# A change to a kernel

A Trainium2 kernel in raw Bass. Each change is traced through the code before it is run; then its result is given, and at the end why.

## The inputs

The reference program's inputs, by name, type and shape:

~~~text
x: float32 [128, 64, 128]
ctx_1024: float32 [128, 64, 128]
L0_attn_Wq: float32 [128, 128]
L0_attn_bq: float32 [128]
L0_attn_Wk: float32 [128, 128]
L0_attn_bk: float32 [128]
L0_attn_Wv: float32 [128, 128]
L0_attn_bv: float32 [128]
L0_ffn_gate_W: float32 [8, 128]
L0_ffn_w1_e: float32 [8, 128, 512]
L0_ffn_w3_e: float32 [8, 128, 512]
L0_ffn_w2_e: float32 [8, 512, 128]
L0_ffn_w1_s: float32 [8, 128, 64]
L0_ffn_w3_s: float32 [8, 128, 64]
L0_ffn_w2_s: float32 [8, 64, 128]
~~~

## The kernel

This version passes the check below. Parts that the changes do not touch are left out, as marked.

~~~python
from contextlib import ExitStack
import concourse.bass as bass
from concourse import mybir
F32 = mybir.dt.float32
F32R = mybir.dt.float32r
BF16 = mybir.dt.bfloat16
I32 = mybir.dt.int32
U32 = mybir.dt.uint32
ACT = mybir.ActivationFunctionType
ALU = mybir.AluOpType
AX = mybir.AxisListType
ds = bass.ds
P = 128
B, S, D = 128, 64, 128
T = B * S
GT = 4
GN = GT * P
# ... lines 18 to 20 left out
E, F, K = 8, 512, 2
FC = F // P
NS, FS = 8, 64
SHARED = E
NB = T * K // P + E
EPS = 1e-5
Q_SCALE = float(D) ** -0.5
X_SCALE = 1.0 / S
ALPHA = 0.5
assert NS * FS == F and 2 * FC == E and NB % 4 == 0 and NG % 2 == 0 and NT <= 256 and 2 * P <= 256 and NB <= 256
class Done:
    def __init__(self, engine, sem, before=0):
        self.engine, self.sem, self.before, self.n = engine, sem, before, 0
# ... lines 34 to 41 left out
class Turns:
    def __init__(self, engine, sem, name, first):
        self.engine, self.sem, self.count = engine, sem, engine.alloc_register(name)
        engine.reg_mov(self.count, first)
    def wait(self, value):
        if isinstance(value, int):
# ... lines 48 to 55 left out
def decoder(nc, x, xT, ctx, ctxT, wqT, bq, wkT, bk, wvT, bv, gwT_in, w1_e, w3_e, w2_e, w1_s, w3_s, w2_s, out):
    stack = ExitStack()
    with stack:
        def sb(name, shape, dt=F32):
            return stack.enter_context(nc.sbuf_tensor(name, shape, dt))
# ... lines 61 to 65 left out
        bank = [*low, kv_bank[:, 0, :], kv_bank[:, 1, :], *high]
# ... lines 67 to 69 left out
        x2_rows = nc.dram_tensor("x2_rows", (T, D), F32, kind="Internal").ap()
        x2T_cols = nc.dram_tensor("x2T_cols", (D, T), F32, kind="Internal").ap()
        y_rows = nc.dram_tensor("y_rows", (T * K + NB * P, D), F32, kind="Internal").ap()
# ... lines 73 to 77 left out
        ident = sb("ident", [P, P])
# ... lines 79 to 81 left out
        src_tab = sb("src_tab", [P, NB], U32)
        dst_tab = sb("dst_tab", [P, NB], U32)
        w_at = sb("w_at", [P, NB], I32)
# ... lines 85 to 90 left out
        iota_blk = sb("iota_blk", [P, NB], BF16)
        first_slot = sb("first_slot", [P, NB])
        unused_row = sb("unused_row", [P, NB])
        pair_code = sb("pair_code", [P, NT * K], I32)
        attention(nc, sem, bank, locals())
        x2_all = sb("x2_all", [P, NT, D])
# ... lines 97 to 99 left out
def attention(nc, sem, bank, m):
# ... lines 101 to 107 left out
    w_hi, w_lo, w2, ident = m["w_hi"], m["w_lo"], m["w2"], m["ident"]
    top_v, top_i, minus_half = m["top_v"], m["top_i"], m["minus_half"]
    stack = ExitStack()
    with stack:
        def sb(name, shape, dt=F32):
            return stack.enter_context(nc.sbuf_tensor(name, shape, dt))
# ... lines 114 to 117 left out
        wT = sb("wT", [P, 3, D])
        gwT = sb("gwT", [P, E])
        bq_two = sb("bq_two", [2, GT * D])
        bq_hi = sb("bq_hi", [2, GT * D], F32R)
        bq_lo = sb("bq_lo", [2, GT * D])
        bq_hl = sb("bq_hl", [P, GT * D], F32R)
# ... lines 124 to 128 left out
        x_res = pair("x_res", [P, GT, D])
        c_in = pair("c_in", [P, GT, D])
# ... lines 131 to 133 left out
        eq = sb("eq", [P, GT, D])
# ... lines 135 to 138 left out
        v = pair("v", [P, GT, D])
        sc_a = sb("sc_a", [P, GT, P])
        sc_x = sb("sc_x", [P, GT, P])
        y1 = sb("y1", [P, GT, D])
        y2 = sb("y2", [P, GT, D])
        x1 = pair("x1_", [P, GT, D])
        x2 = pair("x2_", [P, GT, D])
# ... lines 146 to 164 left out
        y_ok, st_ok, mv_ok, ve_ok, rs_ok, moved_ok, xn_ok = (
            sems(f"{n}1 {n}2") for n in ("y_ok", "st_ok", "mv_ok", "ve_ok", "rs_ok", "moved_ok", "xn_ok"))
# ... lines 167 to 171 left out
        def later(g, n):
            return not isinstance(g, int) or g >= n
        def steps(engine, step, first, stages, split=None):
# ... lines 175 to 195 left out
        def _(sp):
# ... lines 197 to 199 left out
            def step(at):
# ... lines 201 to 205 left out
                if now := at(1):
                    g, gj, gp = now
                    if later(g, 2):
                        sp.wait_ge(y_ok[0], g - 1)
# ... lines 210 to 244 left out
        def _(pool):
            c = Done(pool, consts)
            c.add(nc.gpsimd.memset(ident[:, :], 0.0))
# ... lines 248 to 259 left out
            c.add(nc.gpsimd.affine_select(out=ident[:, :], in_=ident[:, :], compare_op=ALU.not_equal, fill=1.0,
# ... lines 261 to 273 left out
            iota(iota_blk[:, :], [[1, NB]], 0, 0)
            iota(first_slot[:, :], [[P, NB]], 0, 0)
            iota(unused_row[:, :], [[P, NB]], T * K, 1)
# ... lines 277 to 291 left out
            def normalise(n, g, y, to, gp):
                nc.gpsimd.tensor_tensor(to[:, :, :], y[:, :, :], over(mv[n][gp][:, :, 0], D),
# ... lines 294 to 296 left out
                nc.gpsimd.tensor_tensor(to[:, :, :], to[:, :, :], over(rs[n][gp][:, :], D),
                                        ALU.mult).then_inc(xn_ok[n], 1)
            def first_norm(g, gj, gp):
                if later(g, 2):
                    pool.wait_ge(y_ok[1], g - 1)
# ... lines 302 to 321 left out
        def _(pe):
# ... lines 323 to 325 left out
            def transposes(b, of):
                for t in range(GT):
                    last = nc.tensor.transpose(bank[b][:, t * P:(t + 1) * P], of(t), ident[:, :])
# ... lines 329 to 361 left out
            def scores(g, gj, gp):
                pe.wait_ge(kn_ok, g + 1)
                pe.wait_ge(qT_ok, g + 1)
                if later(g, 1):
                    pe.wait_ge(y_ok[0], g)
# ... lines 367 to 371 left out
            def turn_x1(g, gj, gp):
                pe.wait_ge(xn_ok[0], g + 1)
                if later(g, 1):
                    pe.wait_ge(y_ok[1], g)
# ... lines 376 to 424 left out
        def _(act):
            act.dma_start(bq_two[:, :].rearrange("a (j d) -> a j d", j=GT),
                          bq.rearrange("(a b n) -> a b n", a=1, b=1).broadcast_to([2, GT, D])).then_inc(bias_in, 16)
# ... lines 428 to 430 left out
            nc.scalar.activation(bq_hi[:, :], bq_two[:, :], ACT.Copy).then_inc(bhi_ok, 1)
            def split_hi(n):
                act.wait_ge(w_ld[n % 2], 32 * (n // 2 + 1))
                nc.scalar.activation(w_hi[:, n, :, :], w_in[n % 2][:, :, :], ACT.Copy).then_inc(hi_ok, 1)
# ... lines 435 to 458 left out
            def take_qT(g, gj, gp):
# ... lines 460 to 462 left out
                nc.scalar.activation(qT[gp][:, :], bank[0][:, :], ACT.Copy).then_inc(qT_ok, 1)
            def take_v(g, gj, gp):
# ... lines 465 to 467 left out
                nc.scalar.activation(v[gp][:, :, :].rearrange("p t d -> p (t d)"), bank[0][:, :],
                                     ACT.Copy).then_inc(v_ok, 1)
            def take_x1T(g, gj, gp):
# ... lines 471 to 473 left out
                nc.scalar.activation(x1T[:, :], bank[6][:, :], ACT.Copy).then_inc(x1T_ok, 1)
            def cross_block(g, gj, gp):
# ... lines 476 to 478 left out
                for own in (slice(0, S), slice(S, P)):
                    last = nc.scalar.activation(sc_x[own, :, own], tiles(5)[own, :, own], ACT.Copy, scale=X_SCALE)
                last.then_inc(sx_ok, 1)
            def take_x2T(g, gj, gp):
# ... lines 483 to 485 left out
                nc.scalar.activation(x2T[gp][:, :], bank[7][:, :], ACT.Copy).then_inc(x2T_ok, 1)
# ... lines 487 to 506 left out
        def _(dve):
# ... lines 508 to 537 left out
            def add_1(g, gj, gp):
# ... lines 539 to 546 left out
                last.then_inc(y_ok[0], 1)
            def add_2(g, gj, gp):
# ... lines 549 to 551 left out
                nc.vector.tensor_tensor(y2[:, :, :], tiles(6), x1[gp][:, :, :], ALU.add).then_inc(y_ok[1], 1)
            def stats(n, y, g, gj, gp):
                dve.wait_ge(y_ok[n], g + 1)
# ... lines 555 to 633 left out
            nc.vector.tensor_scalar(bq_lo[:, :], bq_lo[:, :], ident[0:2, 1:2], None, ALU.mult).then_inc(blo_ok, 1)
            dve.wait_ge(blo_ok, 2)
            nc.vector.scalar_tensor_tensor(bq_hl[0:2, :], bq_hi[:, :].bitcast(F32), ident[0:2, 0:1], bq_lo[:, :],
# ... lines 637 to 641 left out
def routing(nc, sem, bank, m):
# ... lines 643 to 650 left out
    with stack:
        def sb(name, shape, dt=F32):
            return stack.enter_context(nc.sbuf_tensor(name, shape, dt))
# ... lines 654 to 660 left out
        both = sb("both", [P, NT, E], BF16)
# ... lines 662 to 675 left out
        own = [sb(f"own{n}", [P, NB]) for n in range(2)]
        oh_row = [sb(f"oh_row{n}", [P, P], BF16) for n in range(2 * OC)]
        oh_blk = [sb(f"oh_blk{n}", [P, NB], BF16) for n in range(2 * OC)]
        sg = [sb(f"sg{n}", [P, GN]) for n in range(2)]
        hT = [[sb(f"hT{n}_{c}", [P, GN]) for c in range(FC)] for n in range(2)]
        found = sb("found", [P, NB])
        found_i = sb("found_i", [P, NB], I32)
        place = sb("place", [P, NB])
        moved = sb("moved", [P, NB])
        at_i = sb("at_i", [P, NB], I32)
        at_t = sb("at_t", [P, NB], I32)
        at_p = sb("at_p", [P, NB], I32)
        x2T = sb("r_x2T", [P, GN])
        x_hi = [sb(f"r_x_hi{n}", [P, GN], F32R) for n in range(2)]
        x_lo = [sb(f"r_x_lo{n}", [P, GN], F32R) for n in range(2)]
        x_ld = sem("r_x_ld")
        all_ld = sem("r_all_ld")
        x_hi_ok = sem("r_x_hi_ok")
        x_lo_ok = sem("r_x_lo_ok")
        y_ps = sem("r_y_ps")
# ... lines 696 to 723 left out
        def _(sp):
            def step(g, par, known):
                if later(known, 1):
                    sp.wait_ge(x_lo_ok, g)
# ... lines 728 to 731 left out
        def _(pool):
            def x_low(g, par):
                pool.wait_ge(x_hi_ok, g + 1)
                nc.gpsimd.tensor_tensor(x_lo[par][:, :], x2T[:, :], x_hi[par][:, :].bitcast(F32),
                                        ALU.subtract).then_inc(x_lo_ok, 1)
# ... lines 737 to 744 left out
        def _(pe):
# ... lines 746 to 750 left out
            def up(to, k, c, par):
                w = slice(c * P, (c + 1) * P)
                nc.tensor.matmul(to, w_hi[:, SHARED, k, w], x_hi[par][:, :], start=True, stop=False)
                nc.tensor.matmul(to, w_hi[:, SHARED, k, w], x_lo[par][:, :], start=False, stop=False)
                return nc.tensor.matmul(to, w_lo[:, SHARED, k, w], x_hi[par][:, :], start=False, stop=True)
            def down(g, c, par, known):
# ... lines 757 to 759 left out
                for t in range(GT):
                    last = nc.tensor.matmul(bank[4 + par][:, t * D:(t + 1) * D], hT[par][c][:, t * P:(t + 1) * P],
                                            w2[:, SHARED, c * D:(c + 1) * D],
                                            start=(c == 0 and t == 0), stop=(c == FC - 1),
                                            skip_group_check=True)
                if c == FC - 1:
                    last.then_inc(y_ps, 1)
            def table_of(g, c, known):
                pe.wait_ge(oh_ok, (g - OG0) * FC + c + 1)
                for q in range(OC):
                    at = c % 2 * OC + q
                    last = nc.tensor.matmul(bank[6][:, 0:NB], oh_row[at][:, :], oh_blk[at][:, :],
                                            start=known == OG0 and c == 0 and q == 0, stop=True, skip_group_check=True)
                last.then_inc(oh_used, 1)
            def step(g, par, known):
                for c in range(FC):
                    n = g * FC + c
                    if c == 0:
                        pe.wait_ge(x_lo_ok, g + 1)
# ... lines 779 to 794 left out
        def _(act):
            act.wait_ge(exp_in, 1)
            nc.scalar.activation(e8[:, :, :], e8[:, :, :], ACT.Exp).then_inc(exp_ok, 1)
            def x_high(g, par):
                act.wait_ge(x_ld, 16 * (g + 1))
                nc.scalar.activation(x_hi[par][:, :], x2T[:, :], ACT.Copy).then_inc(x_hi_ok, 1)
            def step(g, par, known):
                for c in range(FC):
# ... lines 803 to 807 left out
                    if c == 1 and (known is None or known + 1 < NG):
                        x_high(g + 1, 1 - par)
            x_high(0, 0)
            groups(act, step)
        @block.vector
        def _(dve):
# ... lines 814 to 862 left out
                last.then_inc(oh_ok, 1)
            def look_back(n):
                if n == 0:
                    dve.wait_ge(oh_used, NK // OC)
                    c_.link(nc.vector.tensor_copy(found[:, :], bank[6][:, 0:NB]))
                    c_.link(nc.vector.tensor_scalar(found_i[:, :], found[:, :].bitcast(I32), 16, None,
                                                    ALU.logical_shift_right))
                    c_.link(nc.vector.tensor_copy(place[:, :], found_i[:, :]))
                if n == 1:
                    c_.link(nc.vector.tensor_scalar(place[:, :], place[:, :], float(-CODE_0), None, ALU.add))
                    c_.add(nc.vector.scalar_tensor_tensor(moved[:, :], place[:, :], 0.0, unused_row[:, :],
                                                          ALU.is_lt, ALU.mult))
                    c_.add(nc.vector.tensor_scalar(at_i[:, :], place[:, :], 0.0, None, ALU.max))
                if n == 2:
                    c_.wait()
                    c_.add(nc.vector.tensor_tensor(dst_tab[:, :], place[:, :], moved[:, :], ALU.max))
                    c_.add(nc.vector.tensor_scalar(at_t[:, :], at_i[:, :], shift + 1, shift,
                                                   ALU.logical_shift_right, ALU.logical_shift_left))
                    c_.add(nc.vector.tensor_scalar(at_p[:, :], at_i[:, :], P - 1, None, ALU.bitwise_and))
                if n == 3:
                    c_.wait()
                    c_.add(nc.vector.tensor_tensor(src_tab[:, :], at_t[:, :], at_p[:, :], ALU.add))
            def add_shared(g, par):
                dve.wait_ge(all_ld, 16 * (g + 1))
                dve.wait_ge(y_ps, g + 1)
                at = x2_all[:, ds(g * GT, GT), :].rearrange("p t d -> p (t d)")
                nc.vector.scalar_tensor_tensor(at, bank[4 + par][:, :], ALPHA / NS, at, ALU.mult,
                                               ALU.add).then_inc(added, 1)
            def aside(n):
                if n == 0:
                    dve.wait_ge(exp_ok, 1)
                    c_.add(nc.vector.reduce_sum(den[:, :], e8[:, :, :], AX.X))
                if n == 1:
                    c_.wait()
                    c_.add(nc.vector.reciprocal(rden[:, :], den[:, :]))
                    c_.add(nc.vector.memset(own[0][:, :], 0.0))
                if n == 2:
                    c_.wait()
                    for k in range(K):
                        c_.add(nc.vector.scalar_tensor_tensor(gates[:, k, :], rden[:, :], 1.0 - ALPHA, e8[:, :, k],
                                                              ALU.mult, ALU.mult))
                if n >= 1:
                    e = n - 1
                    c_.wait()
                    c_.add(nc.vector.scalar_tensor_tensor(own[(e + 1) % 2][:, :], first_slot[:, :], end[:, e:e + 1],
                                                          own[e % 2][:, :], ALU.is_ge, ALU.add))
            def step(g, par, known):
                for c in range(FC):
                    n = g * FC + c
                    if paired(known):
                        one_hots(g, c, known)
                    dve.wait_ge(sg_ok, n + 1)
                    dve.wait_ge(u_ps, n + 1)
                    if c == 0 and later(known, 2):
                        dve.wait_ge(y_ps, g - 1)
                    nc.vector.tensor_tensor(hT[par][c][:, :], sg[c % 2][:, :], bank[2 + c % 2][:, :],
                                            ALU.mult).then_inc(hT_ok, 1)
                    if known is not None and known < 2:
                        place_of(known * FC + c)
                    if c == 1 and later(known, 2):
                        add_shared(g - 2, par)
                    if known is not None and known == OG1:
                        look_back(c)
                    if known is not None and known >= NG - 2:
                        aside((known - NG + 2) * FC + c)
            groups(dve, step)
            c_.wait()
            c_.add(nc.vector.tensor_scalar(w_at[:, :], own[(E - 1) % 2][:, :], float(F), None, ALU.mult))
            for g in range(NG - 2, NG):
                add_shared(g, g % 2)
def experts(nc, sem, bank, m):
    w_hi, w_lo, w2, ident = m["w_hi"], m["w_lo"], m["w2"], m["ident"]
    src_tab, dst_tab, w_at = m["src_tab"], m["dst_tab"], m["w_at"]
    x2_rows, y_rows = m["x2_rows"], m["y_rows"]
    stack = ExitStack()
    with stack:
        def sb(name, shape, dt=F32):
            return stack.enter_context(nc.sbuf_tensor(name, shape, dt))
        R = 4
        src = [sb(f"src{n}", [P, 1], U32) for n in range(R)]
# ... lines 943 to 950 stand in the diff
        src_ok = sem("e_src_ok")
        gathered = [sem(f"e_gathered{n}") for n in range(R)]
        scattered = [sem(f"e_scattered{n}") for n in range(R)]
        xT_ps = sem("e_xT_ps")
        x_hi_ok = sem("e_x_hi_ok")
        x_lo_ok = sem("e_x_lo_ok")
        g_ps = sem("e_g_ps")
        u_ps = sem("e_u_ps")
        sg_ok = sem("e_sg_ok")
        h_ok = sem("e_h_ok")
        hT_ps = sem("e_hT_ps")
# ... lines 962 to 967 stand in the diff
                step(b, b // R, b % R)
            with engine.Fori(2, NB // R - 2) as j:
                for r in range(R):
                    step(j * R + r, j, r, inner=True)
            for b in range(NB - 2 * R, NB + 3):
                step(b, b // R, b % R)
        @block.gpsimd
        def _(pool):
            src_turn = Turns(pool, src_ok, "n_src", 2 * R + 5 + 1)
            y_turn = Turns(pool, y_ok, "n_y", 2 * R - 3 + 1)
            def gather(b, r):
                src_turn.wait(b + 1)
                nc.gpsimd.indirect_dma_start(xg[r][:, :], None, x2_rows,
                                             bass.IndirectOffsetOnAxis(src[r][:, 0:1], 0)
                                             ).then_inc(gathered[r], 16)
            def scatter(b, r):
                y_turn.wait(b + 1)
                nc.gpsimd.indirect_dma_start(y_rows, bass.IndirectOffsetOnAxis(dst[r][:, 0:1], 0),
                                             y[r][:, :], None).then_inc(scattered[r], 16)
            for b in range(5):
                gather(b, b % R)
            def step(b, j, r, inner=False):
                if inner or b >= 3:
                    scatter(b - 3, (r - 3) % R)
                if inner or b + 5 < NB:
                    gather(b + 5, (r + 5) % R)
            steps(pool, step)
            for n in range(R):
                pool.wait_ge(scattered[n], 16 * (NB // R))
        @block.tensor
        def _(pe):
            at_reg = [pe.alloc_register(f"w_at{n}") for n in range(2)]
            w2_at_reg = [pe.alloc_register(f"w2_at{n}") for n in range(2)]
            def look_up(b, par):
                pe.reg_load(at_reg[par], w_at[0:1, ds(b, 1)])
            def weights_at(regs, par):
                return pe.snap(regs[par], min_val=0, max_val=(E - 1) * F)
            def product(to, x, at):
                def columns(w):
                    return w[:, :, :, :].rearrange("p e k f -> p (e k f)")[:, ds(at, F)]
                nc.tensor.matmul(to, x[0], columns(w_hi), start=True, stop=False)
# ... lines 1009 to 1035 stand in the diff
                    pe.wait_ge(h_ok, b)
                    for c in range(FC):
                        last = nc.tensor.transpose(bank[4 + other][:, c * P:(c + 1) * P],
                                                   h[other][:, c * P:(c + 1) * P], ident[:, :])
                    last.then_inc(hT_ps, 1)
# ... lines 1041 to 1050 stand in the diff
                if inner or b < NB:
                    pe.reg_mov(w2_at_reg[par], at_reg[par])
# ... lines 1053 to 1072 stand in the diff
            steps(act, step)
        @block.vector
# ... lines 1075 to 1083 stand in the diff
            take_x(0, 0)
            stage(R, 0)
            take_x(1, 1)
            def step(b, j, r, inner=False):
# ... lines 1088 to 1105 stand in the diff
def combine(nc, sem, bank, m):
    x2_all, gates, minus_half, y_rows, out_rows = m["x2_all"], m["gates"], m["minus_half"], m["y_rows"], m["out_rows"]
    group_rows = m["group_rows"]
    stack = ExitStack()
    with stack:
        def sb(name, shape, dt=F32):
            return stack.enter_context(nc.sbuf_tensor(name, shape, dt))
        def pair(name, shape):
            return [sb(f"{name}{n}", shape) for n in range(2)]
        R = 4
        def ring(name, shape):
            return [sb(f"{name}{n}", shape) for n in range(R)]
        yk = ring("yk", [P, GT, K, D])
        z = ring("z", [P, GT, D])
        mv = ring("f_mv", [P, GT, 2])
        ve = ring("f_ve", [P, GT])
        rs = ring("f_rs", [P, GT])
        shift = ring("f_shift", [P, GT])
        first = pair("first", [P, GT, D])
        part = pair("part", [P, GT, D])
        st = pair("f_st", [P, GT, 6])
        res = pair("res", [P, GT, D])
        y_ld = [sem(f"f_y_ld{n}") for n in range(R)]
        stored = [sem(f"f_stored{n}") for n in range(2)]
        first_ok, part_ok, z_ok, st_ok, mv_ok, ve_ok, rs_ok, shift_ok, res_ok = (
            sem(f"f_{n}") for n in "first_ok part_ok z_ok st_ok mv_ok ve_ok rs_ok shift_ok res_ok".split())
        block = stack.enter_context(nc.Block())
        def groups(engine, step):
            for g in range(R):
                step(g, 0, g)
            with engine.Fori(1, NG // R) as j:
                for r in range(R):
                    step(j * R + r, j, r)
        def later(g, n):
            return not isinstance(g, int) or g >= n
        @block.sync
        def _(sp):
            def load(g, r):
                sp.dma_start(yk[r][:, :, :, :].rearrange("p t k d -> p (t k) d"),
                             y_rows[ds(g * GN * K, GN * K), :].rearrange("(n p) d -> p n d", p=P)
                             ).then_inc(y_ld[r], 16)
            def store(g, par):
                sp.wait_ge(res_ok, g + 1)
                sp.dma_start(group_rows(out_rows, g), res[par][:, :, :]).then_inc(stored[par], 16)
            LAG = R + 2
            for g in range(R):
                load(g, g)
            for g in range(R, 2 * R):
                sp.wait_ge(part_ok, g - R + 1)
                load(g, g % R)
                if g >= LAG:
                    store(g - LAG, (g - LAG) % 2)
            with sp.Fori(2, NG // R) as j:
                for r in range(R):
                    g = j * R + r
                    sp.wait_ge(part_ok, g - R + 1)
                    load(g, r)
                    store(g - LAG, (r - LAG) % 2)
            for g in range(NG - LAG, NG):
                store(g, g % 2)
            for n in range(2):
                sp.wait_ge(stored[n], 16 * (NG // 2))
        @block.scalar
        def _(act):
            def normalise(g, r):
                act.wait_ge(shift_ok, g + 1)
                if later(g, 2):
                    act.wait_ge(stored[r % 2], stores_before(g, r))
                for t in range(GT):
                    last = nc.scalar.activation(res[r % 2][:, t, :], z[r][:, t, :], ACT.Identity,
                                                bias=shift[r][:, t:t + 1], scale=rs[r][:, t:t + 1])
                last.then_inc(res_ok, 1)
            def stores_before(g, r):
                return 16 * (g // 2) if isinstance(g, int) else 8 * (g - r % 2)
            def step(g, j, r):
                act.wait_ge(y_ld[r], 16 * (j + 1))
                if later(g, 2):
                    act.wait_ge(part_ok, g - 1)
                for t in range(GT):
                    last = nc.scalar.activation(first[r % 2][:, t, :], yk[r][:, t, 0, :], ACT.Copy,
# ... lines 1186 to 1249 left out
def kernel(**inputs):
# ... lines 1251 to 1256 left out
    def laid_out(name):
        if name in _TOKENS_LAST:
            return inputs[_TOKENS_LAST[name]].reshape(T, D).T
# ... lines 1260 to 1264 left out
    out = nc.dram_tensor("out_0_dram", (B, S, D), _mybir.dt.float32, kind="ExternalOutput").ap()
# ... lines 1266 to 1268 left out
~~~

## The check

Each version is built for the chip and then run in the instruction-level simulator with its race detector on. The run must end, and the outputs must be finite and agree with the reference within bounds. A version can fail by a data race, a semaphore race, a deadlock, NaN or inf, wrong values, a read of memory that it has not written, or a refusal by the build. The simulator fills memory that was never written with NaN and refuses most reads of bytes that still belong to an earlier tile. The race detector takes semaphore waits and drains, with what follows from them, as order. Queue order serves between TensorE's matmuls and transposes, except in the row-tile case below; on another engine it does not order a compute instruction's write after an earlier compute instruction's read, whatever the distance. It also counts as data races, when nothing orders them, two engines on one PSUM bank and 32-partition quadrant, reads included; two matmuls from different row tiles of one tiling mode into one bank and quadrant; and two Pool instructions in which different Q7 cores both read or both write the same 16 partitions, the cores being counted from each operand's start partition. A wait on an engine's compute instruction covers its earlier compute instructions. Most reads of SBUF or PSUM bytes last written under another tensor's name are refused, padding included.

## Change 1, to the kernel above

~~~diff
--- before.py
+++ after.py
@@ -943,8 +943,8 @@
         dst = [sb(f"dst{n}", [P, 1], U32) for n in range(R)]
         xg = [sb(f"xg{n}", [P, D]) for n in range(R)]
         y = [sb(f"e_y{n}", [P, D]) for n in range(R)]
-        x_hi = [sb(f"e_x_hi{n}", [P, P], F32R) for n in range(2)]
-        x_lo = [sb(f"e_x_lo{n}", [P, P], F32R) for n in range(2)]
+        x_hi = [sb(f"e_x_hi{n}", [P, P], F32R) for n in range(R)]
+        x_lo = [sb(f"e_x_lo{n}", [P, P], F32R) for n in range(R)]
         sg = [sb(f"e_sg{n}", [P, F]) for n in range(2)]
         h = [sb(f"e_h{n}", [P, F]) for n in range(2)]
         hT = [sb(f"e_hT{n}", [P, F]) for n in range(2)]
@@ -962,6 +962,10 @@
         hT_ok = sem("e_hT_ok")
         y_ps = sem("e_y_ps")
         y_ok = sem("e_y_ok")
+        def x_cols(r):
+            return bank[6 + (r + 1) % 2][:, 0:P]
+        def y_cols(r):
+            return bank[6 + r % 2][:, P:P + D]
         block = stack.enter_context(nc.Block())
         def steps(engine, step):
             for b in range(2 * R):
@@ -1009,27 +1013,29 @@
                 nc.tensor.matmul(to, x[1], columns(w_hi), start=False, stop=False)
                 return nc.tensor.matmul(to, x[0], columns(w_lo), start=False, stop=True)
             def transpose_x(b, j, r):
-                if not isinstance(b, int) or b >= 1:
-                    pe.wait_ge(x_lo_ok, b)
+                if not isinstance(b, int) or b >= 2:
+                    pe.wait_ge(x_lo_ok, b - 1)
+                if not isinstance(b, int) or b >= 7:
+                    pe.wait_ge(y_ok, b - 6)
                 pe.wait_ge(gathered[r], 16 * (j + 1))
-                nc.tensor.transpose(bank[7][:, 0:P], xg[r][:, :], ident[:, :]).then_inc(xT_ps, 1)
+                nc.tensor.transpose(x_cols(r), xg[r][:, :], ident[:, :]).then_inc(xT_ps, 1)
             look_up(0, 0)
-            for b in range(2):
+            for b in range(3):
                 transpose_x(b, 0, b)
             def step(b, j, r, inner=False):
                 par, other = r % 2, 1 - r % 2
                 if inner or b < NB:
                     at = weights_at(at_reg, par)
                     pe.wait_ge(x_lo_ok, b + 1)
-                    x = (x_hi[par][:, :], x_lo[par][:, :])
+                    x = (x_hi[r][:, :], x_lo[r][:, :])
                     if inner or b >= 2:
                         pe.wait_ge(sg_ok, b - 1)
                     product(bank[par][:, :], x, at * 2).then_inc(g_ps, 1)
                     if inner or b >= 2:
                         pe.wait_ge(h_ok, b - 1)
                     product(bank[2 + par][:, :], x, at * 2 + F).then_inc(u_ps, 1)
-                if inner or b + 2 < NB:
-                    transpose_x(b + 2, j + (r + 2) // R, (r + 2) % R)
+                if inner or b + 3 < NB:
+                    transpose_x(b + 3, j + (r + 3) // R, (r + 3) % R)
                 if inner or b + 1 < NB:
                     look_up(b + 1, other)
                 if inner or 1 <= b <= NB:
@@ -1041,10 +1047,10 @@
                 if inner or 2 <= b <= NB + 1:
                     before = weights_at(w2_at_reg, par)
                     pe.wait_ge(hT_ok, b - 1)
-                    if inner or b >= 3:
-                        pe.wait_ge(y_ok, b - 2)
+                    if inner or b + 3 >= NB and b >= 4:
+                        pe.wait_ge(y_ok, b - 3)
                     for c in range(FC):
-                        last = nc.tensor.matmul(bank[6][:, 0:D], hT[par][:, c * P:(c + 1) * P],
+                        last = nc.tensor.matmul(y_cols(par), hT[par][:, c * P:(c + 1) * P],
                                                 w2[:, :, :].rearrange("p e f -> p (e f)")[:, ds(before + c * D, D)],
                                                 start=(c == 0), stop=(c == FC - 1))
                     last.then_inc(y_ps, 1)
@@ -1053,20 +1059,22 @@
             steps(pe, step)
         @block.scalar
         def _(act):
-            def x_high(b, par):
+            def x_high(b, r):
                 act.wait_ge(xT_ps, b + 1)
-                nc.scalar.activation(x_hi[par][:, :], bank[7][:, 0:P], ACT.Copy).then_inc(x_hi_ok, 1)
+                if not isinstance(b, int) or b >= 5:
+                    act.wait_ge(y_ps, b - 4)
+                nc.scalar.activation(x_hi[r][:, :], x_cols(r), ACT.Copy).then_inc(x_hi_ok, 1)
             for b in range(2):
                 x_high(b, b)
             def step(b, j, r, inner=False):
                 par, other = r % 2, 1 - r % 2
+                if inner or b + 2 < NB:
+                    x_high(b + 2, (r + 2) % R)
                 if inner or b < NB:
                     act.wait_ge(g_ps, b + 1)
                     if inner or b >= 2:
                         act.wait_ge(h_ok, b - 1)
                     nc.scalar.activation(sg[par][:, :], bank[par][:, :], ACT.Silu).then_inc(sg_ok, 1)
-                if inner or b + 2 < NB:
-                    x_high(b + 2, par)
                 if inner or 1 <= b <= NB:
                     act.wait_ge(hT_ps, b)
                     nc.scalar.activation(hT[other][:, :], bank[4 + other][:, :], ACT.Copy).then_inc(hT_ok, 1)
@@ -1075,9 +1083,9 @@
         def _(dve):
             def stage(b, r):
                 nc.vector.tensor_copy(src[r][:, :], src_tab[:, ds(b, 1)]).then_inc(src_ok, 1)
-            def take_x(b, par):
+            def take_x(b, r):
                 dve.wait_ge(x_hi_ok, b + 1)
-                nc.vector.tensor_tensor(x_lo[par][:, :], bank[7][:, 0:P], x_hi[par][:, :].bitcast(F32),
+                nc.vector.tensor_tensor(x_lo[r][:, :], x_cols(r), x_hi[r][:, :].bitcast(F32),
                                         ALU.subtract).then_inc(x_lo_ok, 1)
             for b in range(R):
                 stage(b, b)
@@ -1088,18 +1096,20 @@
                 par, other = r % 2, 1 - r % 2
                 if inner or b >= 3:
                     dve.wait_ge(y_ps, b - 2)
+                    if inner or b + 2 < NB:
+                        dve.wait_ge(x_hi_ok, b + 3)
                     at = (r - 3) % R
                     if inner or b >= 3 + R:
                         dve.wait_ge(scattered[at], 16 * (j - 1 + r // 3))
                     nc.vector.tensor_copy(dst[at][:, :], dst_tab[:, ds(b - 3, 1)])
-                    nc.vector.tensor_copy(y[at][:, :], bank[6][:, 0:D]).then_inc(y_ok, 1)
+                    nc.vector.tensor_copy(y[at][:, :], y_cols(at)).then_inc(y_ok, 1)
                 if inner or b < NB:
                     dve.wait_ge(sg_ok, b + 1)
                     dve.wait_ge(u_ps, b + 1)
                     nc.vector.tensor_tensor(h[par][:, :], sg[par][:, :], bank[2 + par][:, :],
                                             ALU.mult).then_inc(h_ok, 1)
                 if inner or b + 2 < NB:
-                    take_x(b + 2, par)
+                    take_x(b + 2, (r + 2) % R)
                 if inner or b + 5 < NB:
                     stage(b + 5, (r + 1) % R)
             steps(dve, step)
~~~

### Trace

1. The diff in order.
   - SBUF: `x_hi`, `x_lo` go from 2 to `R`=4 tiles of 512 B per partition.
   - Helpers: `x_cols(r)` is columns 0:128 of bank 7 (even block) or 6 (odd). `y_cols(r)` is columns 128:256 of bank 6 (even) or 7 (odd).
   - PE: `transpose_x` waits `x_lo_ok >= b-1` and, from b=7, `y_ok >= b-6`. Three transposes are issued up front, and step b issues transpose b+3. The y matmul writes `y_cols(par)`; its `y_ok` wait is now `b-3` and exists only when `b+3 >= NB`.
   - ACT: `x_high` waits `y_ps >= b-4` from b=5 and moves to the front of the step.
   - DVE: `take_x` uses index r. The y copy also waits `x_hi_ok >= b+3` while `b+2 < NB`.

2. Names and order. X_k is the transpose, XH_k the ACT copy, XL_k the DVE subtract, Y_k the y matmuls, YC_k the DVE y copy.
   - PE step b: product b, X_{b+3}, hT transposes of b-1, Y_{b-2}.
   - ACT step b: XH_{b+2}, Silu b, hT copy of b-1.
   - DVE step b: YC_{b-3}, h_b, XL_{b+2}, stage b+5.
   - NB = 8192*2/128 + 8 = 136.
   - X_k shares a bank with Y_j when k and j differ in parity.

3. SBUF and operands. Growth is 4 × 512 B = 2 KiB, small. All new PSUM operands are fp32 on PE, ACT or DVE, which the Trainium skill's PSUM page allows. Each DVE subtract has one PSUM input. x tiles are written under their own names before use: XH_0 writes `x_hi[0]`, XL_0 `x_lo[0]`, and product 0 waits `x_lo_ok >= 1`. Legal.

4. Is reuse of the four x slots safe? XH_{b+2} overwrites slot (b+2)%4, last read by product b-2. XH_{b+2} waits `xT_ps >= b+3`, which means X_{b+2} from PE step b-1, issued after product b-2. For b=4, X_6 is in PE step 3 and product 2 is in step 2. XL_6 follows through `x_hi_ok`. The order stands.

5. Is X_k safe against older readers in its bank? X_6 (bank 7, step 3) waits `x_lo_ok >= 5`, so XL_4 and XH_4 are done. X_8 (step 5) waits `y_ok >= 2`, so YC_1, the copy of Y_1 from step 3, is done. X_7 waits `y_ok >= 1`, covering YC_0 in bank 6. No gap here.

6. Does Y_{b-2} write the bank while XH_{b+3} reads X_{b+3}? At step 5, X_8 then Y_3, both in bank 7. XH_8 waits `y_ps >= 4`, met by Y_3. At the start, XH_5 waits `y_ps >= 1`, which is Y_0 (bank 6, step 2, where X_5 was issued). That line closes it, and XL_8 follows XH_8.

7. ACT against DVE. YC_{b-3} and XH_{b+2} share a bank. At b=6, YC_3 and XH_8 are both in bank 7, and DVE waits `x_hi_ok >= 9`, so XH_8 is finished. The preceding copy in that bank, YC_1, precedes X_8 through `y_ok >= 2`, hence XH_8. Ordered on both sides.

8. Accumulation: the Trainium skill's PSUM page says `first_mm` clears bits over the whole bank and quadrants. Each Y group runs its four matmuls back to back on PE, with no X transpose between them, so no open group is cut. The X transposes here do not accumulate. Values hold.

9. Can the new waits form a cycle? At DVE step 6, `x_hi_ok >= 9` needs XH_8: `xT_ps >= 9` (PE step 5) and `y_ps >= 4` (Y_3, step 5). PE step 5 needs `x_lo_ok >= 7` (XL_6, DVE step 4), `y_ok >= 2` (YC_1, DVE step 4) and `h_ok >= 5` (h_4, DVE step 4). ACT step 5 needs hT transposes of block 4, in PE step 5. The gather of block 8 needs stage 8 (DVE step 3) and, before it, scatter 0 (DVE step 3). All point backwards. No cycle. `xg` reuse also closes: gather b+5 follows stage b+5, which follows XL_{b+2}, after X_{b+1}.

10. Is Y_{b-2} ordered after XL_{b+1}, which reads the same bank? Steady case b=5: Y_3 and XL_6 both use bank 7. In the same PE step X_8 waits `x_lo_ok >= 7`, which is XL_6. In the interior the transpose's wait protects the y matmul.

11. The tail loses that transpose. Take b = NB-3 = 133. `b + 3 < NB` is false, so no X_136 and no `x_lo_ok >= 135`. Y_131 writes `y_cols(1)`, bank 7. XL_134 reads `x_cols(134 % 4 = 2)`, bank 6+(3%2) = 7. It is issued in DVE step 132.
    - Product 133: `x_lo_ok >= 134` covers only XL_133.
    - `sg_ok >= 132` and `h_ok >= 132` are older.
    - hT transposes: `h_ok >= 133` is h_132, in DVE step 132 but before XL_134.
    - `hT_ok >= 132`: the ACT hT copy of block 131, in ACT step 132. It covers XH_134, and ACT's own waits do not reach XL_134.
    - `y_ok >= b-3 = 130`: YC_129, the first half of DVE step 132, again before XL_134.

    None of them reaches XL_134. The removed wait of `b-2` = 131 would mean YC_130 in DVE step 133, after XL_134.

12. Next trip, b=134: Y_132 writes bank 6, and XL_135 (DVE step 133) reads `x_cols(3)`, bank 6. Product 134 waits `x_lo_ok >= 135` (XL_134). `h_ok >= 134` is h_133, before XL_135. `y_ok >= 131` is YC_130, before h_133. The same hole. At b=135 product 135 waits `x_lo_ok >= 136`, and Y_133 is covered.

13. The columns differ (0:128 against 128:256), yet the Trainium skill's PSUM page says another address in the same bank and quadrant still collides between engines. Both operands span all 128 partitions, so every quadrant overlaps.

14. Weighing. The interior, startup, slots, accumulation and progress close. The missing order at b=133, and again at b=134, is present on every schedule for a detector that works from waits: PE writing y against DVE reading the x columns of one bank. No earlier failure appears. The forecast is a data race of the PSUM bank kind.

Verdict before the run: it fails with a data race (chance of passing: 6 in 100).

### Result

The version failed with a data race.

~~~text
PsumBankConflict: PSUM bank conflict (core 0): PE WRITE(bank7) and the earlier DVE READ(bank7) both use PSUM bank 7, partitions 0-31, and nothing orders them: the earlier instruction is DVE instruction #1720 and engine PE is only synchronized with DVE instructions through #1719.
Prior Instruction I-6412 : DVE TensorTensor wait:S[e_x_hi_ok]>=135 out=[dt.float32r@e_x_lo2_set:[[128, 128], [1, 128]]] in=[dt.float32@bank7_set:[[512, 128], [1, 128]], dt.float32@e_x_hi2_set:[[128, 128], [1, 128]]] op=AluOpType.subtract  update:S[e_x_lo_ok]++1
Current Instruction I-5772 :  PE Matmult out=[dt.float32@bank7_set+128:[[512, 128], [1, 128]]] in=[dt.float32@w2_set:R[PE_tmp_5770][[4608, 128], [1, 128]], dt.float32@e_hT1_set:[[512, 128], [1, 128]]] start_tensor_calc=True stop_tensor_calc=False tile_size=(128, 128) tile_position=(0, 0) 
~~~

## Trying a fix

Step 11 found it: DVE #1720, waiting `e_x_hi_ok` >= 135, is XL_134; PE's Y_131 writes bank 7 knowing DVE only through #1719, h_132. Step 12 holds for bank 6. PE needs `x_lo_ok >= b + 2` before y at both tail steps, supplied where the transpose's wait disappears.

~~~diff
--- before.py
+++ after.py
@@ -1048,4 +1048,6 @@
                     before = weights_at(w2_at_reg, par)
                     pe.wait_ge(hT_ok, b - 1)
+                    if not inner and b + 3 >= NB > b + 1:
+                        pe.wait_ge(x_lo_ok, b + 2)
                     if inner or b + 3 >= NB and b >= 4:
                         pe.wait_ge(y_ok, b - 3)
~~~

At b=133 and 134 PE now waits for XL_134 and XL_135 before Y_131 and Y_132; at b=135 product 135 already waits for 136. XL_135 needs YC_130 and XH_135, both fed by Y_130 from PE step 132, so no cycle arises. No space is added. The other bank pairs, slots and tail copies trace as ordered. The remaining risk is a fault hidden in left-out lines, which weighs little. Chance of passing: 93 in 100.

The patched version passed the check.

The pass confirms the order at b=133. The run did not test b=134 alone, but the recount shows the same gap there. The patch cures the fault: PE now waits for XL_134 and XL_135, and other trips keep their waits. What it gives up is any overlap of Y_131 with XL_134 and of Y_132 with XL_135, which share a bank. The patched version was not run on a chip.

## Why change 1 failed

The deciding rule is one bank and quadrant at a time for two engines, whatever the columns. It is in the check's terms and in the Trainium skill's PSUM page, which says colliding accesses raise an error and can corrupt data. Before the change y sat only in bank 6 and x only in bank 7, so these lines needed no order. A chip is exposed whenever the two overlap; not run.

The trace in hindsight. The forecast was right, and for the right cause; step 11 decided it. Step 1 is false where it says that the `y_ok` wait of `b-3` "exists only when `b+3 >= NB`". The condition is `inner or b + 3 >= NB and b >= 4`, so it also stands in every inner trip, b = 8 to 127; the finding is unaffected. The second gap, of step 12, is not in the message; recounted, it holds, and the patched version closes it with the wait for 136.

To carry over. When two PSUM streams are moved into shared banks and their order rests on a wait inside a guarded prefetch, follow the last trips where the guard stops that prefetch, and check each remaining write against the other engine's last reads of the bank.
